# A change to a kernel

A Trainium2 kernel in Tile. Each change is traced through the code before it is run; then its result is given, and at the end why.

## The inputs

From the reference program:

~~~python
kernel_name = 'mk_cond_resid_d2_seqx_r4_1578d0'
~~~

The reference program's inputs, by name, type and shape:

~~~text
x: float32 [8, 256, 1024]
condB_coeff: float32 [8]
itok_B_0_23: int32 [8]
mask_Bx4096x4096_ik1: int32 [8, 1024, 1024]
L0_cond_W: float32 [1024, 1024]
L0_cond_b: float32 [1024]
L1_cond_W: float32 [1024, 1024]
L1_cond_b: float32 [1024]
L1_cond_lora_As: float32 [32, 1024, 16]
L1_cond_lora_Bs: float32 [32, 16, 1024]
~~~

## The kernel

This version passes the check below.

~~~python
from contextlib import ExitStack
import concourse.bass as bass
import concourse.tile as tile
from concourse import mybir
from concourse._compat import with_exitstack
from concourse.masks import make_identity
F32 = mybir.dt.float32
I32 = mybir.dt.int32
AF = mybir.ActivationFunctionType
ALU = mybir.AluOpType
P = 128
OH = 512
CG = 2
OQ = 256
SCALING = 2.0
@with_exitstack
def kernel_body(
    ctx: ExitStack,
    tc: tile.TileContext,
    xT: bass.AP,
    coeff: bass.AP,
    itok: bass.AP,
    mask: bass.AP,
    w0T: bass.AP,
    b0: bass.AP,
    w1T: bass.AP,
    b1: bass.AP,
    lora_a: bass.AP,
    lora_b: bass.AP,
    outT: bass.AP,
):
    nc = tc.nc
    B, NG, _, _, T = xT.shape
    R = lora_b.shape[1]
    SLOTS = lora_b.shape[0]
    D = lora_b.shape[2]
    NC = D // P
    TPH = OH // P
    GB = 4
    NGROUP = B // GB
    S = 32
    const = ctx.enter_context(tc.tile_pool(name="const", bufs=1))
    mpool = ctx.enter_context(tc.tile_pool(name="mask", bufs=3))
    wpool = ctx.enter_context(tc.tile_pool(name="weff", bufs=3))
    xpool = ctx.enter_context(tc.tile_pool(name="x", bufs=2))
    ypool = ctx.enter_context(tc.tile_pool(name="y", bufs=1))
    tpool = ctx.enter_context(tc.tile_pool(name="T", bufs=6))
    spool = ctx.enter_context(tc.tile_pool(name="t", bufs=8))
    lpool = ctx.enter_context(tc.tile_pool(name="leaf", bufs=7))
    qpool = ctx.enter_context(tc.tile_pool(name="q", bufs=16))
    bpool = ctx.enter_context(tc.tile_pool(name="lb", bufs=1))
    dram = ctx.enter_context(tc.tile_pool(name="dram", bufs=1, space=bass.MemoryType.DRAM))
    psum = ctx.enter_context(tc.tile_pool(name="ps", bufs=8, space=bass.MemoryType.PSUM))
    coeff_bc = const.tile([P, B], F32, tag="coeff", name="coeff_bc")
    nc.scalar.dma_start(coeff_bc, coeff.to_broadcast([P, B]))
    itok_sb = const.tile([1, B], I32, tag="itok", name="itok_sb")
    nc.gpsimd.dma_start(itok_sb, itok)
    b0_sb = const.tile([P, NC], F32, tag="b0", name="b0_sb")
    nc.gpsimd.dma_start(b0_sb, b0)
    two_c = const.tile([P, B], F32, tag="two_c", name="two_c")
    nc.vector.tensor_scalar_mul(two_c, coeff_bc, 2.0)
    neg_c = const.tile([P, B], F32, tag="neg_c", name="neg_c")
    nc.vector.tensor_scalar_mul(neg_c, coeff_bc, -1.0)
    ONE = R
    lb_pad = const.tile([P, D], F32, tag="lb", name="lb_pad")
    nc.gpsimd.memset(lb_pad, 0.0)
    nc.gpsimd.dma_start(lb_pad[ONE : ONE + 1, :], b1)
    h_one, h_diff = [], []
    for i in range(GB):
        t = const.tile([P, T], F32, tag=f"h{i}", name=f"h_{i}")
        nc.gpsimd.memset(t, 0.0)
        h_one.append(t)
    ones = const.tile([1, T], F32, tag="ones", name="ones")
    nc.gpsimd.memset(ones, 1.0)
    for i in range(GB):
        nc.gpsimd.dma_start(h_one[i][ONE : ONE + 1, :], ones)
    for i in range(2):
        t = const.tile([P, T], F32, tag=f"hd{i}", name=f"hd_{i}")
        nc.gpsimd.memset(t, 0.0)
        h_diff.append(t)
    ident = const.tile([P, P], F32, tag="ident", name="ident")
    make_identity(nc, ident)
    x_sb, m_sb, weff, w0_sb, raw = {}, {}, {}, {}, {}
    pieces = [(b, h, g) for b in range(B) for h in range(2) for g in range(NG)]
    def quad(name):
        return qpool.tile([P, CG, OQ], F32, tag="q", name=name)
    def load(k: int):
        b, h, g = pieces[k]
        m_sb[k] = mpool.tile([P, CG, OH], I32, tag="m", name=f"m_{k}")
        nc.sync.dma_start(m_sb[k], mask[b, h, g])
        if b == 0:
            w0_sb[h, g] = const.tile([P, CG, OH], F32, tag=f"w0{h}{g}", name=f"w0_{h}_{g}")
            nc.sync.dma_start(w0_sb[h, g], w0T[h, g])
        if h == 0:
            x_sb[b, g] = xpool.tile([P, CG, T], F32, tag=f"x{g}", name=f"x_{b}_{g}")
            nc.sync.dma_start(x_sb[b, g], xT[b, g])
        if b == 1:
            n = h * NG + g
            for q, r in ((n // 2, 2 * (n % 2)), (n // 2, 2 * (n % 2) + 1)):
                raw[q, r] = quad(f"w1_{q}_{r}")
                nc.sync.dma_start(raw[q, r], w1T[q, r])
    def build(k: int):
        b, h, g = pieces[k]
        w = wpool.tile([P, CG, OH], F32, tag="w", name=f"w_{k}")
        nc.scalar.activation(
            w, m_sb.pop(k), AF.Identity, bias=neg_c[:, b : b + 1], scale=two_c[:, b : b + 1]
        )
        nc.vector.tensor_add(w, w, w0_sb[h, g])
        weff[k] = w
    LOADS_AHEAD = 4
    BUILDS_AHEAD = 2
    n_pieces = len(pieces)
    def bank(name):
        return psum.tile([P, 2, T], F32, tag="ps", name=name)
    def first_layer(b: int, h: int, y, beside):
        ps = [bank(f"ps1_{b}_{h}_{i}") for i in range(TPH // 2)]
        for g in range(NG):
            k = (b * 2 + h) * NG + g
            if k + LOADS_AHEAD < n_pieces:
                load(k + LOADS_AHEAD)
            if k + BUILDS_AHEAD < n_pieces:
                build(k + BUILDS_AHEAD)
            w = weff.pop(k)
            for c in range(CG):
                for j in range(TPH):
                    first = g == 0 and c == 0
                    nc.tensor.matmul(
                        ps[j // 2][:, j % 2, :],
                        lhsT=w[:, c, j * P : (j + 1) * P],
                        rhs=x_sb[b, g][:, c, :],
                        start=first and j % 2 == 0,
                        stop=g == NG - 1 and c == CG - 1,
                        skip_group_check=True,
                    )
            beside()
        for j in range(TPH):
            ot = h * TPH + j
            nc.vector.scalar_tensor_tensor(
                y[:, j, :],
                ps[j // 2][:, j % 2, :],
                b0_sb[:, ot : ot + 1],
                x_sb[b, ot // CG][:, ot % CG, :],
                ALU.add,
                ALU.add,
            )
    leaf_at = {}
    def keep(outer, inner, t):
        leaf_at[outer, inner] = dram.tile(
            [P, CG, OQ], F32, tag=f"{outer}{inner}", name=f"leaf_{outer}_{inner}"
        )
        nc.gpsimd.dma_start(leaf_at[outer, inner], t)
    def combine_weights():
        quads = {
            f"A{i + 1}{j + 1}": {
                (u, v): raw[2 * i + u, 2 * j + v] for u in range(2) for v in range(2)
            }
            for i in range(2)
            for j in range(2)
        }
        for q in range(NG):
            for c in range(CG):
                d = raw[q, q][:, c, c * P : (c + 1) * P]
                nc.vector.tensor_add(d, d, ident)
                yield
        def inner(name, blocks, own):
            a11, a12, a21, a22 = (blocks[u, v] for u in range(2) for v in range(2))
            s = {}
            for n in ("s1", "s2", "s3", "s4"):
                s[n] = lpool.tile([P, CG, OQ], F32, tag="l", name=f"{name}_{n}")
                if n == "s1":
                    nc.vector.tensor_add(s[n], a21, a22)
                elif n == "s2":
                    nc.vector.tensor_sub(s[n], s["s1"], a11)
                elif n == "s3":
                    nc.vector.tensor_sub(s[n], a11, a21)
                else:
                    nc.vector.tensor_sub(s[n], a12, s["s2"])
                keep(name, n, s[n])
                yield
            for n, t in (("a11", a11), ("a12", a12), ("a22", a22)):
                if n in own:
                    keep(name, n, t)
        def outer(name, op, x, y):
            tiles = [tpool.tile([P, 2, CG, OQ], F32, tag="T", name=f"{name}_{u}") for u in range(2)]
            out = {(u, v): tiles[u][:, v] for u in range(2) for v in range(2)}
            for uv in out:
                op(out[uv], x[uv], y[uv])
                yield
            quads[name] = out
        for i, j, name in ((0, 0, "A11"), (0, 1, "A12"), (1, 1, "A22")):
            for n, (u, v) in (("a11", (0, 0)), ("a12", (0, 1)), ("a22", (1, 1))):
                leaf_at[name, n] = w1T[2 * i + u, 2 * j + v]
        every = ("a11", "a12", "a22")
        yield from inner("A11", quads["A11"], ("a11", "a22"))
        yield from inner("A12", quads["A12"], ())
        yield from inner("A22", quads["A22"], ("a11", "a22"))
        yield from outer("S1", nc.vector.tensor_add, quads["A21"], quads["A22"])
        yield from inner("S1", quads["S1"], every)
        yield from outer("S2", nc.vector.tensor_sub, quads["S1"], quads["A11"])
        yield from inner("S2", quads["S2"], every)
        yield from outer("S4", nc.vector.tensor_sub, quads["A12"], quads["S2"])
        yield from inner("S4", quads["S4"], every)
        yield from outer("S3", nc.vector.tensor_sub, quads["A11"], quads["A21"])
        yield from inner("S3", quads["S3"], every)
    la_of = {}
    def load_adapters(group: int):
        a = bpool.tile([P, GB, NC, R], F32, tag="la", name=f"la_{group}")
        for i in range(GB):
            b = GB * group + i
            slot = nc.gpsimd.value_load(itok_sb[0:1, b : b + 1], min_val=0, max_val=SLOTS - 1)
            nc.gpsimd.dma_start(
                a[:, i].rearrange("p c r -> p (c r)"),
                lora_a[bass.ds(slot, 1)].rearrange("s p f -> (s p) f"),
            )
            nc.gpsimd.dma_start(
                lb_pad[i * S : i * S + R, :],
                lora_b[bass.ds(slot, 1)].rearrange("s r o -> (s r) o"),
            )
        bd = bpool.tile([P, 2, OQ], F32, tag="lbd", name=f"lbd_{group}")
        for i in range(2):
            lo = lb_pad[:, i * OH : i * OH + OQ]
            nc.gpsimd.tensor_sub(bd[:, i, :], lo, lb_pad[:, i * OH + OQ : (i + 1) * OH])
        la_of[group] = a, bd
    class Right:
        def __init__(self, name, tiles):
            self.name = name
            self.b = {(u, v): tiles[v][:, 2 * u : 2 * u + 2, :] for u in range(2) for v in range(2)}
            self.t = {}
        def sums(self):
            b, t = self.b, self.t
            for n in ("t1", "t2", "t3", "t4"):
                t[n] = spool.tile([P, CG, T], F32, tag="t", name=f"{self.name}_{n}")
                if n == "t1":
                    nc.vector.tensor_sub(t[n], b[0, 1], b[0, 0])
                elif n == "t2":
                    nc.vector.tensor_sub(t[n], b[1, 1], t["t1"])
                elif n == "t3":
                    nc.vector.tensor_sub(t[n], b[1, 1], b[0, 1])
                else:
                    nc.vector.tensor_sub(t[n], b[1, 0], t["t2"])
                yield
    def second_layer(group: int, y, first, second):
        a, bd = la_of[group]
        halves = [[[y[2 * j + v][i] for v in range(2)] for j in range(2)] for i in range(2)]
        (b11, b12), (b21, b22) = halves
        left_leaf, right = {}, {}
        def load_leaves(name):
            for n in ("a11", "s1", "s2", "a12", "s3", "a22", "s4"):
                t = lpool.tile([P, CG, OQ], F32, tag="l", name=f"l{group}_{name}_{n}")
                nc.sync.dma_start(t, leaf_at[name, n])
                left_leaf[name, n] = t
        def big(name, x, y):
            tiles = []
            for v in range(2):
                t = tpool.tile([P, TPH, T], F32, tag="T", name=f"{name}_{group}_{v}")
                nc.vector.tensor_sub(t, x[v], y[v])
                tiles.append(t)
            return tiles
        def product(ps, l, r, first=False):
            for c in range(CG):
                for j in range(2):
                    nc.tensor.matmul(
                        ps[:, j, :],
                        lhsT=l[:, c, j * P : (j + 1) * P],
                        rhs=r[:, c, :],
                        start=first and c == 0 and j == 0,
                        stop=False,
                        skip_group_check=True,
                    )
        def up(ps, cols, h):
            for j in range(2):
                nc.tensor.matmul(
                    ps[:, j, :],
                    lhsT=cols[:, j * P : (j + 1) * P],
                    rhs=h,
                    start=False,
                    stop=True,
                    skip_group_check=True,
                )
        def down():
            ph = bank(f"psh_{group}")
            for c in range(NC):
                for i in range(GB):
                    nc.tensor.matmul(
                        ph[i * S : i * S + R, 0, :],
                        lhsT=a[:, i, c, :],
                        rhs=y[i][c // TPH][:, c % TPH, :],
                        start=(c == 0),
                        stop=(c == NC - 1),
                    )
            for i in range(GB):
                rows = slice(i * S, i * S + R)
                nc.scalar.mul(h_one[i][rows, :], ph[rows, 0, :], SCALING)
                nc.scalar.mul(
                    h_diff[i % 2][rows, :], ph[rows, 0, :], SCALING if i < 2 else -SCALING
                )
        banks = {}
        def begin(n, name, r):
            banks[n] = bank(f"X_{group}_{n}")
            product(banks[n], left_leaf[name, "a11"], r.b[0, 0], first=True)
        def read(out, ps, other=None):
            if other is None:
                nc.scalar.copy(out, ps)
            else:
                nc.vector.tensor_add(out, ps, other)
        def store(o, i, j, u, v):
            nc.gpsimd.dma_start(outT[GB * group + 2 * j + v, 2 * i + u], o)
        UV = [(0, 0), (0, 1), (1, 1), (1, 0)]
        def run(n, name, r, seed, out, adapters, nxt, dest, beside):
            leaf = {k: left_leaf.pop((name, k)) for k in ("a11", "s1", "s2", "a12", "s3", "a22", "s4")}
            other = seed or {uv: None for uv in UV}
            X = banks.pop(n)
            if adapters:
                i, h = adapters
                lo = lb_pad[:, i * OH : i * OH + OQ]
                hi = lb_pad[:, i * OH + OQ : (i + 1) * OH]
            read(out[0, 0], X, other[0, 0])
            Z = bank(f"Z_{group}_{n}")
            product(Z, leaf["s1"], r.t["t1"], first=True)
            if adapters:
                up(Z, hi, h[1])
            product(X, leaf["s2"], r.t["t2"])
            next(beside, None)
            read(out[0, 1], X, other[0, 1])
            Y = bank(f"Y_{group}_{n}")
            product(Y, leaf["a12"], r.b[1, 0], first=True)
            if adapters:
                up(Y, lo, h[0])
            read(out[0, 0], Y, out[0, 0])
            if dest:
                store(out[0, 0], *dest, 0, 0)
            product(X, leaf["s3"], r.t["t3"])
            next(beside, None)
            read(out[1, 1], X, other[1, 1])
            read(out[1, 1], Z, out[1, 1])
            if dest:
                store(out[1, 1], *dest, 1, 1)
            nxt()
            next(beside, None)
            product(X, leaf["a22"], r.t["t4"])
            if adapters:
                up(X, hi, h[0])
            read(out[1, 0], X, other[1, 0])
            if dest:
                store(out[1, 0], *dest, 1, 0)
            next(beside, None)
            product(Z, leaf["s4"], r.b[1, 1])
            if adapters:
                up(Z, bd[:, i, :], h[1])
            read(out[0, 1], Z, out[0, 1])
            if dest:
                store(out[0, 1], *dest, 0, 1)
            for _ in beside:
                pass
        def quads(name):
            return {(u, v): quad(f"{name}{u}{v}_{group}") for u, v in UV}
        h_lo, h_hi = h_one[:2], h_one[2:]
        plan = ["A11", "A12", "S1", "S2", "S4", "S3", "A22"]
        r = {"A11": first, "A12": second, "S4": Right(f"b22_{group}", b22)}
        def make_right(name, tiles):
            r[name] = Right(f"{name}_{group}", tiles)
            return r[name]
        def follow(n):
            def go():
                if n == 1:
                    down()
                if n < len(plan):
                    load_leaves(plan[n])
                    begin(n, plan[n], r[plan[n]])
            return go
        big_t = {}
        def beside_1():
            big_t[1] = big("T1", b12, b11)
            yield
            yield
            yield from make_right("S1", big_t[1]).sums()
        def beside_2():
            big_t[2] = big("T2", b22, big_t[1])
            yield
            yield
            yield from make_right("S2", big_t[2]).sums()
        def beside_3():
            yield from r["S4"].sums()
        def beside_4():
            big_t[3] = big("T3", b22, b12)
            yield
            yield from make_right("S3", big_t[3]).sums()
        def beside_5():
            big_t[4] = big("T4", b21, big_t[2])
            yield
            yield from make_right("A22", big_t[4]).sums()
        load_leaves("A11")
        begin(0, "A11", first)
        none = iter(())
        e1 = quads("e1")
        run(0, "A11", first, None, e1, None, follow(1), None, beside_1())
        c11 = quads("c11")
        run(1, "A12", second, e1, c11, (0, h_lo), follow(2), (0, 0), beside_2())
        e5 = quads("e5")
        run(2, "S1", r["S1"], None, e5, None, follow(3), None, beside_3())
        run(3, "S2", r["S2"], e1, e1, None, follow(4), None, beside_4())
        c12 = quads("c12")
        for uv in UV:
            nc.vector.tensor_add(c12[uv], e1[uv], e5[uv])
        run(4, "S4", r["S4"], c12, c12, (0, h_hi), follow(5), (0, 1), beside_5())
        run(5, "S3", r["S3"], e1, e1, (1, h_hi), follow(6), None, none)
        for u, v in UV:
            nc.vector.tensor_add(e5[u, v], e1[u, v], e5[u, v])
            store(e5[u, v], 1, 1, u, v)
        run(6, "A22", r["A22"], e1, e1, (1, h_diff), follow(7), (1, 0), none)
    for k in range(LOADS_AHEAD):
        load(k)
    for k in range(BUILDS_AHEAD):
        build(k)
    sums = iter(())
    def step():
        for _ in range(3):
            next(sums, None)
    for group in range(NGROUP):
        load_adapters(group)
        y = [
            [
                ypool.tile([P, TPH, T], F32, tag=f"y{i}{h}", name=f"y_{GB * group + i}_{h}")
                for h in range(2)
            ]
            for i in range(GB)
        ]
        first = Right(f"b11_{group}", [y[0][0], y[1][0]])
        second = Right(f"b21_{group}", [y[0][1], y[1][1]])
        for i in range(GB):
            for h in range(2):
                if i == 1 and h == 1 and group == 0:
                    sums = combine_weights()
                if i == 3:
                    for _ in (first, second)[h].sums():
                        pass
                first_layer(GB * group + i, h, y[i][h], step)
        for _ in sums:
            pass
        second_layer(group, y, first, second)
def kernel(
    x,
    condB_coeff,
    itok_B_0_23,
    mask_Bx4096x4096_ik1,
    L0_cond_W,
    L0_cond_b,
    L1_cond_W,
    L1_cond_b,
    L1_cond_lora_As,
    L1_cond_lora_Bs,
):
    import concourse.bacc as bacc
    import numpy as np
    from concourse.bass_utils import run_bass_kernel_spmd
    def laid(a):
        return np.ascontiguousarray(a)
    x = np.asarray(x)
    B, T, D = x.shape
    NG = D // (CG * P)
    def pieces(a):
        lead = a.shape[:-2]
        n = len(lead)
        a = a.reshape(*lead, NG, CG, P, D // OH, OH)
        return laid(a.transpose(*range(n), n + 3, n, n + 2, n + 1, n + 4))
    As = np.asarray(L1_cond_lora_As)
    slots, _, R = As.shape
    arrays = {
        "xT": laid(x.transpose(0, 2, 1).reshape(B, NG, CG, P, T).transpose(0, 1, 3, 2, 4)),
        "coeff": laid(np.asarray(condB_coeff).reshape(1, B)),
        "itok": laid(np.asarray(itok_B_0_23).reshape(1, B)),
        "mask": pieces(np.asarray(mask_Bx4096x4096_ik1)),
        "w0T": pieces(np.asarray(L0_cond_W).T),
        "b0": laid(np.asarray(L0_cond_b).reshape(D // P, P).T),
        "w1T": laid(
            np.asarray(L1_cond_W).reshape(NG, OQ, NG, CG, P).transpose(0, 2, 4, 3, 1)
        ),
        "b1": laid(np.asarray(L1_cond_b).reshape(1, D)),
        "lora_a": laid(
            As.reshape(slots, D // P, P, R).transpose(0, 2, 1, 3).reshape(slots, P, (D // P) * R)
        ),
        "lora_b": laid(np.asarray(L1_cond_lora_Bs)),
    }
    nc = bacc.Bacc("TRN2", target_bir_lowering=False, num_devices=1)
    args = [
        nc.dram_tensor(name, a.shape, mybir.dt.from_np(a.dtype), kind="ExternalInput").ap()
        for name, a in arrays.items()
    ]
    outT = nc.dram_tensor("outT", (B, NG, P, CG, T), F32, kind="ExternalOutput").ap()
    with tile.TileContext(nc) as tc:
        kernel_body(tc, *args, outT)
    r = run_bass_kernel_spmd(nc, [arrays], core_ids=[0])
    outT = np.asarray(r.results[0]["outT"]).transpose(0, 1, 3, 2, 4).reshape(B, D, T)
    return laid(outT.transpose(0, 2, 1))
~~~

## The check

Each version is built for the chip and then run in the instruction-level simulator with its race detector on. The run must end, and the outputs must be finite and agree with the reference within bounds. A version can fail by a data race, a semaphore race, a deadlock, NaN or inf, wrong values, a read of memory that it has not written, or a refusal by the build. The simulator fills memory that was never written with NaN and refuses most reads of bytes that still belong to an earlier tile. Tile gives a tile its slot at its first write; tiles of one tag take their slots in the order in which the code first writes them, while other ready work may be reordered; a deadlock over slots is found when the kernel is built.

## Change 1, to the kernel above

~~~diff
--- before.py
+++ after.py
@@ -47,7 +47,7 @@
     tpool = ctx.enter_context(tc.tile_pool(name="T", bufs=6))
     spool = ctx.enter_context(tc.tile_pool(name="t", bufs=8))
     lpool = ctx.enter_context(tc.tile_pool(name="leaf", bufs=7))
-    qpool = ctx.enter_context(tc.tile_pool(name="q", bufs=16))
+    qpool = ctx.enter_context(tc.tile_pool(name="q", bufs=20))
     bpool = ctx.enter_context(tc.tile_pool(name="lb", bufs=1))
     dram = ctx.enter_context(tc.tile_pool(name="dram", bufs=1, space=bass.MemoryType.DRAM))
     psum = ctx.enter_context(tc.tile_pool(name="ps", bufs=8, space=bass.MemoryType.PSUM))
@@ -61,23 +61,16 @@
     nc.vector.tensor_scalar_mul(two_c, coeff_bc, 2.0)
     neg_c = const.tile([P, B], F32, tag="neg_c", name="neg_c")
     nc.vector.tensor_scalar_mul(neg_c, coeff_bc, -1.0)
-    ONE = R
     lb_pad = const.tile([P, D], F32, tag="lb", name="lb_pad")
     nc.gpsimd.memset(lb_pad, 0.0)
-    nc.gpsimd.dma_start(lb_pad[ONE : ONE + 1, :], b1)
-    h_one, h_diff = [], []
-    for i in range(GB):
-        t = const.tile([P, T], F32, tag=f"h{i}", name=f"h_{i}")
-        nc.gpsimd.memset(t, 0.0)
-        h_one.append(t)
+    h_sb = const.tile([P, T], F32, tag="h", name="h_sb")
+    nc.gpsimd.memset(h_sb, 0.0)
     ones = const.tile([1, T], F32, tag="ones", name="ones")
     nc.gpsimd.memset(ones, 1.0)
     for i in range(GB):
-        nc.gpsimd.dma_start(h_one[i][ONE : ONE + 1, :], ones)
-    for i in range(2):
-        t = const.tile([P, T], F32, tag=f"hd{i}", name=f"hd_{i}")
-        nc.gpsimd.memset(t, 0.0)
-        h_diff.append(t)
+        one = slice(i * S + R, i * S + R + 1)
+        nc.gpsimd.dma_start(lb_pad[one, :], b1)
+        nc.gpsimd.dma_start(h_sb[one, :], ones)
     ident = const.tile([P, P], F32, tag="ident", name="ident")
     make_identity(nc, ident)
     x_sb, m_sb, weff, w0_sb, raw = {}, {}, {}, {}, {}
@@ -216,11 +209,7 @@
                 lb_pad[i * S : i * S + R, :],
                 lora_b[bass.ds(slot, 1)].rearrange("s r o -> (s r) o"),
             )
-        bd = bpool.tile([P, 2, OQ], F32, tag="lbd", name=f"lbd_{group}")
-        for i in range(2):
-            lo = lb_pad[:, i * OH : i * OH + OQ]
-            nc.gpsimd.tensor_sub(bd[:, i, :], lo, lb_pad[:, i * OH + OQ : (i + 1) * OH])
-        la_of[group] = a, bd
+        la_of[group] = a
     class Right:
         def __init__(self, name, tiles):
             self.name = name
@@ -240,7 +229,7 @@
                     nc.vector.tensor_sub(t[n], b[1, 0], t["t2"])
                 yield
     def second_layer(group: int, y, first, second):
-        a, bd = la_of[group]
+        a = la_of[group]
         halves = [[[y[2 * j + v][i] for v in range(2)] for j in range(2)] for i in range(2)]
         (b11, b12), (b21, b22) = halves
         left_leaf, right = {}, {}
@@ -267,16 +256,22 @@
                         stop=False,
                         skip_group_check=True,
                     )
-        def up(ps, cols, h):
+        def up(i, u, dest):
+            ps = [bank(f"G{b}_{group}_{i}{u}") for b in range(GB)]
             for j in range(2):
-                nc.tensor.matmul(
-                    ps[:, j, :],
-                    lhsT=cols[:, j * P : (j + 1) * P],
-                    rhs=h,
-                    start=False,
-                    stop=True,
-                    skip_group_check=True,
-                )
+                o = (2 * i + u) * OQ + j * P
+                for b in range(GB):
+                    rows = slice(b * S, (b + 1) * S)
+                    nc.tensor.matmul(
+                        ps[b][:, j, :],
+                        lhsT=lb_pad[rows, o : o + P],
+                        rhs=h_sb[rows, :],
+                        start=j == 0,
+                        stop=j == 1,
+                        skip_group_check=True,
+                    )
+            for b in range(GB):
+                nc.scalar.copy(dest[b // 2][u, b % 2], ps[b])
         def down():
             ph = bank(f"psh_{group}")
             for c in range(NC):
@@ -290,10 +285,7 @@
                     )
             for i in range(GB):
                 rows = slice(i * S, i * S + R)
-                nc.scalar.mul(h_one[i][rows, :], ph[rows, 0, :], SCALING)
-                nc.scalar.mul(
-                    h_diff[i % 2][rows, :], ph[rows, 0, :], SCALING if i < 2 else -SCALING
-                )
+                nc.scalar.mul(h_sb[rows, :], ph[rows, 0, :], SCALING)
         banks = {}
         def begin(n, name, r):
             banks[n] = bank(f"X_{group}_{n}")
@@ -306,108 +298,104 @@
         def store(o, i, j, u, v):
             nc.gpsimd.dma_start(outT[GB * group + 2 * j + v, 2 * i + u], o)
         UV = [(0, 0), (0, 1), (1, 1), (1, 0)]
-        def run(n, name, r, seed, out, adapters, nxt, dest, beside):
+        def run(n, name, r, seed, out, dest=None, beside=None, early=None, mid=None, late=None, then=None):
             leaf = {k: left_leaf.pop((name, k)) for k in ("a11", "s1", "s2", "a12", "s3", "a22", "s4")}
             other = seed or {uv: None for uv in UV}
+            beside = beside or iter(())
             X = banks.pop(n)
-            if adapters:
-                i, h = adapters
-                lo = lb_pad[:, i * OH : i * OH + OQ]
-                hi = lb_pad[:, i * OH + OQ : (i + 1) * OH]
+            def done(uv):
+                if dest:
+                    store(out[uv], *dest, *uv)
+                if then:
+                    then(uv)
             read(out[0, 0], X, other[0, 0])
             Z = bank(f"Z_{group}_{n}")
             product(Z, leaf["s1"], r.t["t1"], first=True)
-            if adapters:
-                up(Z, hi, h[1])
+            if early:
+                early()
             product(X, leaf["s2"], r.t["t2"])
             next(beside, None)
             read(out[0, 1], X, other[0, 1])
             Y = bank(f"Y_{group}_{n}")
             product(Y, leaf["a12"], r.b[1, 0], first=True)
-            if adapters:
-                up(Y, lo, h[0])
             read(out[0, 0], Y, out[0, 0])
-            if dest:
-                store(out[0, 0], *dest, 0, 0)
+            done((0, 0))
+            if mid:
+                mid()
             product(X, leaf["s3"], r.t["t3"])
             next(beside, None)
             read(out[1, 1], X, other[1, 1])
             read(out[1, 1], Z, out[1, 1])
-            if dest:
-                store(out[1, 1], *dest, 1, 1)
-            nxt()
+            done((1, 1))
+            if n + 1 < len(plan):
+                load_leaves(plan[n + 1])
+                begin(n + 1, plan[n + 1], right[plan[n + 1]])
             next(beside, None)
             product(X, leaf["a22"], r.t["t4"])
-            if adapters:
-                up(X, hi, h[0])
             read(out[1, 0], X, other[1, 0])
-            if dest:
-                store(out[1, 0], *dest, 1, 0)
+            done((1, 0))
             next(beside, None)
+            if late:
+                late()
             product(Z, leaf["s4"], r.b[1, 1])
-            if adapters:
-                up(Z, bd[:, i, :], h[1])
             read(out[0, 1], Z, out[0, 1])
-            if dest:
-                store(out[0, 1], *dest, 0, 1)
+            done((0, 1))
             for _ in beside:
                 pass
         def quads(name):
             return {(u, v): quad(f"{name}{u}{v}_{group}") for u, v in UV}
-        h_lo, h_hi = h_one[:2], h_one[2:]
+        def add(o, x):
+            nc.vector.tensor_add(o, o, x)
         plan = ["A11", "A12", "S1", "S2", "S4", "S3", "A22"]
-        r = {"A11": first, "A12": second, "S4": Right(f"b22_{group}", b22)}
-        def make_right(name, tiles):
-            r[name] = Right(f"{name}_{group}", tiles)
-            return r[name]
-        def follow(n):
-            def go():
-                if n == 1:
-                    down()
-                if n < len(plan):
-                    load_leaves(plan[n])
-                    begin(n, plan[n], r[plan[n]])
-            return go
+        right.update({"A11": first, "A12": second, "S4": Right(f"b22_{group}", b22)})
         big_t = {}
-        def beside_1():
-            big_t[1] = big("T1", b12, b11)
+        def outer_sum(n, x, y, left):
+            big_t[n] = big(f"T{n}", x, y)
+            right[left] = Right(f"T{n}_{group}", big_t[n])
             yield
             yield
-            yield from make_right("S1", big_t[1]).sums()
-        def beside_2():
-            big_t[2] = big("T2", b22, big_t[1])
-            yield
-            yield
-            yield from make_right("S2", big_t[2]).sums()
-        def beside_3():
-            yield from r["S4"].sums()
-        def beside_4():
-            big_t[3] = big("T3", b22, b12)
-            yield
-            yield from make_right("S3", big_t[3]).sums()
-        def beside_5():
-            big_t[4] = big("T4", b21, big_t[2])
-            yield
-            yield from make_right("A22", big_t[4]).sums()
+            yield from right[left].sums()
+        def inner_sums(left):
+            yield from right[left].sums()
         load_leaves("A11")
         begin(0, "A11", first)
-        none = iter(())
-        e1 = quads("e1")
-        run(0, "A11", first, None, e1, None, follow(1), None, beside_1())
-        c11 = quads("c11")
-        run(1, "A12", second, e1, c11, (0, h_lo), follow(2), (0, 0), beside_2())
+        e1, c11, c12 = quads("e1"), quads("c11"), quads("c12")
+        lower = (c11, c12)
+        run(
+            0, "A11", first, None, e1,
+            beside=outer_sum(1, b12, b11, "S1"),
+            early=down,
+            mid=lambda: up(0, 0, lower),
+            late=lambda: up(0, 1, lower),
+            then=lambda uv: add(c11[0, 0], e1[0, 0]) if uv == (1, 1) else None,
+        )
+        for uv in UV[1:]:
+            add(c11[uv], e1[uv])
+        run(1, "A12", second, c11, c11, dest=(0, 0), beside=outer_sum(2, b22, big_t[1], "S2"))
         e5 = quads("e5")
-        run(2, "S1", r["S1"], None, e5, None, follow(3), None, beside_3())
-        run(3, "S2", r["S2"], e1, e1, None, follow(4), None, beside_4())
-        c12 = quads("c12")
-        for uv in UV:
-            nc.vector.tensor_add(c12[uv], e1[uv], e5[uv])
-        run(4, "S4", r["S4"], c12, c12, (0, h_hi), follow(5), (0, 1), beside_5())
-        run(5, "S3", r["S3"], e1, e1, (1, h_hi), follow(6), None, none)
-        for u, v in UV:
-            nc.vector.tensor_add(e5[u, v], e1[u, v], e5[u, v])
-            store(e5[u, v], 1, 1, u, v)
-        run(6, "A22", r["A22"], e1, e1, (1, h_diff), follow(7), (1, 0), none)
+        run(2, "S1", right["S1"], None, e5, beside=inner_sums("S4"), then=lambda uv: add(c12[uv], e5[uv]))
+        run(
+            3, "S2", right["S2"], e1, e1,
+            beside=outer_sum(3, b22, b12, "S3"),
+            then=lambda uv: add(c12[uv], e1[uv]),
+        )
+        c21, c22 = quads("c21"), quads("c22")
+        upper = (c21, c22)
+        run(
+            4, "S4", right["S4"], c12, c12,
+            dest=(0, 1),
+            beside=outer_sum(4, b21, big_t[2], "A22"),
+            mid=lambda: up(1, 0, upper),
+            late=lambda: up(1, 1, upper),
+        )
+        run(5, "S3", right["S3"], e1, e1, then=lambda uv: add(c21[uv], e1[uv]))
+        def last_quarter():
+            for u, v in UV:
+                add(c22[u, v], e5[u, v])
+                add(c22[u, v], e1[u, v])
+                store(c22[u, v], 1, 1, u, v)
+                yield
+        run(6, "A22", right["A22"], c21, c21, dest=(1, 0), beside=last_quarter())
     for k in range(LOADS_AHEAD):
         load(k)
     for k in range(BUILDS_AHEAD):
~~~

### Trace

1. Hunks in order.
- `qpool`: bufs 16 to 20, tag "q".
- Constants: four `h{i}` and two `hd{i}` tiles become one `h_sb`. `b1` now goes to rows 16, 48, 80, 112 of `lb_pad` (`i * S + R`), and `ones` goes to the same rows of `h_sb`.
- `load_adapters`: tile `lbd` goes, and `la_of[group]` holds `a` alone.
- `up`: four banks per call, K=32 row slices, then ScalarE copies into `dest`.
- `down`: writes `h_sb[rows, :]` only.
- `run`: the adapter arguments become callbacks `early`, `mid`, `late`, `then`, and the next product is begun inside.
- Schedule: `outer_sum`, `inner_sums`, new quads c21 and c22, and `last_quarter`.

2. Shapes. The 4x4 blocking by `OQ` gives D=1024, NC=8, NG=4. A bank tile [P,2,T] is read into a [P,2,256] quad, so T=256 and one bank tile is 2048 bytes.

3. Does SBUF still fit? Bytes per partition:
- const: lb 4096, h 1024, ones 1024, ident 512, w0 8*4096=32768, small tiles about 200; total 39624.
- mask 12288, weff 12288, x 4*2*2048=16384, y 8*4096=32768.
- T 6*4096=24576, t 16384, leaf 14336, q 20*2048=40960, la 4*8*16*4=2048.
- Running: 39624, 51912, 64200, 80584, 113352, 137928, 154312, 168648, 209608, 211656.

The Trainium skill's SBUF page gives about 208 KiB usable, so about 1,200 bytes are left. The old total was 1024 less (+8192 for q, -5120 for h, -2048 for lbd). With R=16, la is 2048 and the total 211656, which still fits.

4. Constants. `nc.gpsimd.memset(lb_pad, 0.0)` and `nc.gpsimd.memset(h_sb, 0.0)` precede the row DMAs, which Tile orders as overlapping writes. `load_adapters` writes rows i*32 to i*32+R-1, so row i*32+R keeps `b1`. `down` writes the same R rows of `h_sb`, so the ones stay. Rows above R are zero in both. Every row that `lb_pad[rows, o : o + P]` and `h_sb[rows, :]` read is written.

5. Are the K=32 matmuls legal and free of collisions? Starts are 0, 32, 64, 96 for both operands and the output starts at partition 0, which are legal tile positions. Different row tiles of one tiling mode may run at once, and the Trainium skill's PSUM page makes two of them writing one bank × quadrant at once a collision. For j=0, b=0..3 write `ps[0]`..`ps[3]`; for j=1, the same b writes the same `ps[b]`. Each bank sees one row tile, so `ps[b][:, j, :]` settles it. Reuse of a bank by another row tile waits for `nc.scalar.copy(dest[b // 2][u, b % 2], ps[b])`.

6. Flags. `start=j == 0` clears the bank's bits and writes columns 0-255. j=1 finds its columns' bits clear and overwrites. Each column gets one matmul, and nothing stale is added.

7. Indices. For b=3, i=0, u=1: o = 256 + j*128, destination `lower[1][1,1]` = c12[1,1]. `store` sends c12[1,1] to batch 4*group+2*1+1, block 1. Batch and row block match.

8. Can PSUM slots run out? Run 0 first writes: X0, Z0, psh, Y0, G0..G3, X1, four more G. At `mid`, X0, Z0, psh, Y0 and four G make 8 of 8, even with nothing freed. X1 then needs one. X0 and Z0 are held by later work, but psh is free after the four `nc.scalar.mul` and Y0 after its read, neither depending on X1. A fixed rotation would hand X1 the slot of X0, whose release comes later in the code. Tile allocates from a free pool, however, so psh or Y0 serves. At `late`, Z0, X1 and four G make six, since `read(out[1, 0], X, ...)` is issued earlier. In run 4, X4, Z4, Y4 and four G make seven, and X5 makes eight.

9. Can tag "q" run out? Group 0 starts after `for _ in sums: pass`, so the 16 raw tiles have their last accesses issued. Run 0 writes e1 (4), c11 (4), c12 (4); run 2 writes e5, giving 16. c11 is stored for the last time in run 1. In run 4, e1 4 + c12 4 + e5 4 + c21 4 + c22 4 = 20, exactly the new count. The slots left by c11 depend on gpsimd stores that wait for no later tile. Group 1's first e1 waits on completed work of group 0. No cycle.

10. Tags "T" and "t". T1..T4 are two tiles each, and T4 in run 4 takes T1's slots, last read in run 2. For "t", S1's four sums reuse A11's four. S1_t1 comes at the third `next(beside, None)`, after the t1 product. S1_t4 comes in the final drain, after `product(X, leaf["a22"], r.t["t4"])`. In run 2, S4_t4 comes at the fourth next, also after that product. S3 and A22 are later than or equal to the old places. These close.

11. Leaves: `load_leaves(plan[n + 1])` requests seven while a22 and s4 of the current product are unread. The sync queue's sixth load waits for the a22 product. PE needs only a11 from that queue for `begin`, and a11 is loaded first. The added `late` matmuls need only `lb_pad` and `h_sb`. No cycle.

12. Are `right` entries present when begun? Run 0 begins A12 (set by `update`), run 1 S1 (made at run 0's first next), run 2 S2 (run 1), run 3 S4, run 4 S3 (run 3), run 5 A22 (run 4). `big_t[1]` is evaluated as an argument of run 1, after run 0 made it; `big_t[2]` likewise in the call of run 4. The sums S1, S2, S4, S3, A22 finish in runs 0, 1, 2, 3, 4, each before its use.

13. Is each accumulator written before it is added to, and once per term?
- c11[0,0] is copied by `up(0, 0, lower)` at `mid`; `add(c11[0, 0], e1[0, 0])` fires at uv (1,1), later, when e1[0,0] is final. The other three follow run 0, after `late`. Run 1 adds A12·B21.
- c12 = adapter + e5 (run 2) + e1 (run 3) + S4·B22 (run 4). `done(uv)` follows the last `read` of each block.
- c21 and c22 are seeded in run 4. c21 gets e1 in run 5 and A22·T4 in run 6. c22 gets e5 and e1 in `last_quarter`, four bodies over four nexts.

These equal the old Winograd sums. The old h[1]-h[0] trick through `bd` is gone along with its uses, and the bias is in every quarter once.

14. `down` at `early`: all y are written, and `a` is loaded. `h_sb` is written there, before `mid` reads it. In group 1, the rewrite of `lb_pad` and `h_sb` follows group 0's matmul reads in code and is held by Tile's dependencies. PSUM writes of `down` keep their four column tiles. The `add` calls read and write whole SBUF tiles at partition 0, so no quadrant mismatch arises.

15. Weighing. No step reached a fault. The riskiest new access is the four row-tiled matmuls per j, closed by `ps[b][:, j, :]` with one bank per row tile. Next are the tight counts, 8 banks in run 0 and 20 quads in run 4, which rest on allocation from a free pool. The forecast is that the version runs and agrees with the reference.

Verdict before the run: it passes the check (chance of passing: 84 in 100).

### Result

The version passed the check. It also gave the right result on a Trainium2 chip.

## Why change 1 passed

A near version read memory that it had not written, or went out of bounds:

~~~text
RuntimeError: Attempt to read data for sbuf tensor c1100_0_953 (id: 193) accessed memory that's uninitialized
~~~

From that version to this one:

~~~diff
--- before.py
+++ after.py
@@ -368,6 +368,8 @@
             mid=lambda: up(0, 0, lower),
             late=lambda: up(0, 1, lower),
-            then=lambda uv: add(c11[uv], e1[uv]),
+            then=lambda uv: add(c11[0, 0], e1[0, 0]) if uv == (1, 1) else None,
         )
+        for uv in UV[1:]:
+            add(c11[uv], e1[uv])
         run(1, "A12", second, c11, c11, dest=(0, 0), beside=outer_sum(2, b22, big_t[1], "S2"))
         e5 = quads("e5")
~~~

`up` does not add into c11. It writes it for the first time, through `nc.scalar.copy(dest[b // 2][u, b % 2], ps[b])`, and the sum from e1 is added in place afterwards, so the order of the calls carries the correctness. In `run`, `done((0, 0))` comes before `mid()`, `done((1, 1))` and `done((1, 0))` come after `mid()` but before `late()`, and `done((0, 1))` comes last. `mid` is `up(0, 0, lower)`, which writes the u=0 quads. `late` is `up(0, 1, lower)`, which writes the u=1 quads.

The near version used `then=lambda uv: add(c11[uv], e1[uv])`. Its first call, at (0, 0), reads c11[0,0] before `mid`. The message names c1100_0, which is quad c11 at u=0, v=0 of group 0. By the code, (1, 1) and (1, 0) would also come too early, ahead of `late`; that is not run separately.

The passing lines add c11[0,0] only at `uv == (1, 1)`, after `mid` and with e1[0,0] finished. They add the other three in `for uv in UV[1:]`, after `run` returns. c12 gets its first sum in run 2, and c21 and c22 get theirs after run 4, so each is already seeded. The rule that unwritten memory may as a rule not be read comes from the check and the message.

The trace in hindsight. Step 13 decided it: it placed the c11[0,0] add after the copy at `mid` and the other three after `late`, the very order the near version broke. It did not spell out that (1, 1) and (1, 0) are seeded only by `late`.

One aside in step 13 is false: "The old h[1]-h[0] trick through `bd`". `bd` was lo minus hi, a difference of `lb_pad` columns, applied with h[1]; the only difference of h was `h_diff`.

The pass settles, for the build and simulator, the SBUF total (recounted: 211656 of about 212,800 bytes at R=16), the free-pool doubt of step 8 and the 20 quads of step 9. The separate chip run gave the right result with the row-tiled matmuls of step 5. Steps 8 and 9 rested partly on how Tile hands out slots.

To carry over. When an accumulator's first write moves into a callback of a staged routine, list the order of callbacks and per-block completions, and check for each block that the seeding copy precedes the first in-place add.
